# A change to a kernel

A Trainium2 kernel in raw Bass. Each change is traced through the code before it is run; then its result is given, and at the end why.

## The inputs

From the reference program:

~~~python
kernel_name = 'mk_seq_preln_d1_jaxref_r4_23bb2a'
~~~

The reference program's inputs, by name, type and shape:

~~~text
L0_attn_x: float32 [8, 512, 256]
L0_attn_Wq: float32 [256, 256]
L0_attn_bq: float32 [256]
L0_attn_Wk: float32 [256, 256]
L0_attn_bk: float32 [256]
L0_attn_Wv: float32 [256, 256]
L0_attn_bv: float32 [256]
L0_attn_Wo: float32 [256, 256]
L0_attn_bo: float32 [256]
L0_ffn_router_w: float32 [256, 8]
L0_ffn_router_b: float32 [8]
L0_ffn_w_c_fc: float32 [8, 256, 1024]
L0_ffn_b_c_fc: float32 [8, 1, 1024]
L0_ffn_w_gate: float32 [8, 256, 1024]
L0_ffn_b_gate: float32 [8, 1, 1024]
L0_ffn_w_c_proj: float32 [8, 1024, 256]
L0_ffn_b_c_proj: float32 [8, 1, 256]
~~~

## The kernel

This version passes the check below. Parts that the changes do not touch are left out, as marked.

~~~python
import concourse.bass as bass
from concourse import mybir
from contextlib import ExitStack
import numpy as np
F32 = mybir.dt.float32
F32R = mybir.dt.float32r
BF16 = mybir.dt.bfloat16
I32 = mybir.dt.int32
ALU = mybir.AluOpType
ACT = mybir.ActivationFunctionType
AXX = mybir.AxisListType.X
P = 128
BATCH, T, C = 8, 512, 256
TT = T // P
CK = C // P
HEADS, DH = 16, 16
GH = 4
NG = HEADS // GH
# ... lines 19 to 24 left out
E, K, HID = 8, 2, 1024
CAP = int(1.2 * K * T // E)
EROWS = BATCH * CAP
NSLOT = E * EROWS
# ... lines 29 to 43 left out
def wait(eng, sem, n):
    if isinstance(n, int) and n <= 0:
        return
    eng.wait_ge(sem, n)
# ... lines 48 to 51 left out
def there(b, first, last):
    return not isinstance(b, int) or first <= b <= last
# ... lines 54 to 58 left out
class Region:
    def __init__(self, nc, place):
        self.nc, (self.at, self.end) = nc, place
    def skip(self, size):
        self.at += size
    def take(self, name, shape, dt=F32):
        offset = self.at
        self.at += int(np.prod(shape[1:])) * (2 if dt == BF16 else 4)
        assert self.at <= self.end
        return self.nc.alloc_sbuf_tensor_at(name, shape, dt, offset=offset, align_bytes=4)[:]
# ... lines 69 to 73 left out
def attention_phase(nc, d, rt, block, outer):
    ctx = ExitStack()
    with ctx:
        def sb(name, shape, dt=F32):
            return ctx.enter_context(nc.sbuf_tensor(name, shape, dt))
        def sem(name):
            rt[name] = outer.enter_context(nc.semaphore(name))
            return rt[name]
        early, late, kept = (Region(nc, rt[name]) for name in ("early", "late", "kept"))
        rope_table = early.take("rope_table", [P, 2 * T])
        cos, sin = rope_table[:, COS:COS + T], rope_table[:, SIN:SIN + T]
        consts = kept.take("consts_sb", [P, NCONST - 2 * T])
# ... lines 86 to 91 left out
        tri_bf = kept.take("tri_bf", [P, P], BF16)
        ones_bf = kept.take("ones_bf", [P, P], BF16)
        zeros = early.take("zeros", [P, NSLOT * C // P // FILLS])
        wq = [early.take(f"wq_{part}", [P, CK, C], F32R) for part in ("hi", "lo")]
        wk = [early.take(f"wk_{part}", [P, CK, C], F32R) for part in ("hi", "lo")]
        wv = [early.take(f"wv_{part}", [P, CK, C], F32R) for part in ("hi", "lo")]
        wr = kept.take("wr", [P, CK, 32])
        bqk = sb("bqk", [P, 4])
        bv_all = sb("bv_all", [P, C])
        bo_all = kept.take("bo_all", [P, C])
        rb_all = kept.take("rb_all", [P, E])
        attn = late.take("attn", [P, TT, C])
        attnT = late.take("attnT", [P, CK, T])
        xr = late.take("xr", [P, TT, C])
        pv_sb = late.take("pv_sb", [P, T])
        wo = late.take("wo", [P, CK, C])
        hT = late.take("hT", [P, CK, T])
# ... lines 109 to 115 stand in the diff
        rs1 = sb("rs1", [P, 3, TT])
        xn = early.take("xn", [P, TT, C])
        xnT = [early.take(f"xnT_{part}", [P, CK, T], F32R) for part in ("hi", "lo")]
        qk_b = early.take("qk_b", [P, 2, T])
# ... lines 120 to 123 left out
        qst = sb("qst", [ROWS, NG, GH, T], F32R)
        kst = sb("kst", [ROWS, NG, GH, T], F32R)
# ... lines 126 to 128 left out
        rden = kept.take("rden", [P, TT, GH])
        stats2 = kept.take("stats2", [P, TT, 6])
        mv2 = kept.take("mv2", [P, TT, 2])
        rs2 = kept.take("rs2", [P, 3, TT])
        lgT = kept.take("lgT", [P, P])
        logits = kept.take("logits", [P, TT, E])
        top = kept.take("top", [P, 2, TT])
        picked = kept.take("picked", [P, 2, TT])
        eq = kept.take("eq", [P, TT, E])
        onehot = kept.take("onehot", [P, TT, K, E])
        onehot_bf = kept.take("onehot_bf", [P, TT, K, E], BF16)
        posm = kept.take("posm", [P, TT, K, E])
        pos = kept.take("pos", [P, TT, K])
# ... lines 142 to 148 stand in the diff
        pvb = ps[:, 6, :]
        misc = ps[:, 7, :]
        ld_const, ld_w = sem("ld_const"), sem("ld_w")
        ld_proj = [sem(f"ld_proj{i}") for i in range(3)]
        w_high = sem("w_high")
        ld_x, ld_xr, st_x1 = sem("ld_x"), sem("ld_xr"), sem("st_x1")
# ... lines 155 to 161 stand in the diff
        maxT_done, atT_done = sem("maxT_done"), sem("atT_done")
        xT_done, qk_done, v_done = sem("xT_done"), sem("qk_done"), sem("v_done")
        oT_done, o_done, hT_done = sem("oT_done"), sem("o_done"), sem("hT_done")
        lt_done, lg_done, pf_done = sem("lt_done"), sem("lg_done"), sem("pf_done")
# ... lines 166 to 171 left out
        mv1_done, mv2_done, xn_done, h_done = sem("mv1_done"), sem("mv2_done"), sem("xn_done"), sem("h_done")
# ... lines 173 to 176 left out
        dve_step, newton1, newton2 = sem("dve_step"), sem("newton1"), sem("newton2")
        hilo_half = sem("hilo_half")
        sp_passed, dve_passed, pool_passed = sem("sp_passed"), sem("dve_passed"), sem("pool_passed")
# ... lines 180 to 192 stand in the diff
        def bank_of(b, g, u):
            return ps[:, FIRST.index((g, u)), :] if isinstance(b, int) and b == -1 else misc
        def piece_there(b, g, kind):
            s = 4 * b + g
            return {
                "M": there(s, 1, 32) if isinstance(b, int) else True,
                "A": there(s, 3, 34) if isinstance(b, int) else True,
                "X": there(b, -1, 6), "Q": there(b, -1, 6), "V": there(b, -1, 6),
                "T": there(b, 1, 8), "O": there(b, 1, 8),
                "H": there(b, 2, 9), "L": there(b, 2, 9), "R": there(b, 2, 9), "F": there(b, 2, 9),
            }[kind]
        def freed(b, g, kind, n):
            return {
                "M": (negmax_out, 4 * b + g),
                "A": (at_out, 4 * b + g - 2),
                "X": (xl_out, 2 * b + 2 + n + 1),
                "Q": (qk_out, 4 * b + 4 + n + 1),
# ... lines 210 to 215 left out
                "F": (pf_out, b - 2 + 1),
            }[kind]
        def last_piece(b, g, u):
            if isinstance(b, int) and b == -1:
                return None
            keys = sorted(PIECES)
            at = keys.index((g, u))
            for back in range(1, 2 * len(keys)):
                k = at - back
                bb = b if k >= 0 else b - 1
                gg, uu = keys[k % len(keys)]
                kind, n = PIECES[gg, uu]
                if (not isinstance(bb, int) or bb >= -1) and piece_there(bb, gg, kind):
                    if isinstance(bb, int) and bb == -1 and kind not in "XQV":
                        continue
                    return freed(bb, gg, kind, n)
# ... lines 232 to 239 left out
        def in_pairs(bank):
            return ps[:, bank, :].rearrange("p (h k) -> p h k", h=2)
        def scores1(u, width):
# ... lines 243 to 248 stand in the diff
        @block.sync
        def _(sp):
            def load_x(b):
                wait(sp, xn_done, b)
                sp.dma_start(x_in[:], d["x"][bass.ts(b, T), :].rearrange("(t p) c -> p t c", p=P)).then_inc(ld_x, 16)
            def store_hilo(b, n):
                wait(sp, hilo_done, 4 * b + n + 1)
                dst = rt["qk"][b, n % 2, :, bass.ts(n // 2, P), :]
                sp.dma_start(dst.rearrange("h p t -> p h t"), hilo[:, n].bitcast(F32)).then_inc(st_hilo[n // 2], 16)
            def load_stack(b, g):
                wait_apart(sp, st_hilo[g // 2], 32 * (b + 1), sp_passed)
                wait_apart(sp, p2_done, TILES2 * (4 * b + g - 3), sp_passed)
                group = bass.ts(g, GH * DH)
# ... lines 262 to 275 left out
            def body_slot(b, g, u):
                if isinstance(b, int) and (b, g, u) in FIRST_LOAD_AT:
                    rt["load_first_weights"](sp, FIRST_LOAD_AT.index((b, g, u)))
                if u == 0 and g == 0 and there(b, 1, 6):
                    load_x(b + 1)
                if u == 0 and g < 3 and there(b, 1, 7):
# ... lines 282 to 288 stand in the diff
                    sp.dma_start(xr[:], d["x"][bass.ts(b - 1, T), :].rearrange("(t p) c -> p t c", p=P))\
                        .then_inc(ld_xr, 16)
                if (g, u) in ((1, 7), (2, 2), (2, 4), (3, 1)) and there(b, 0, 6):
                    store_hilo(b + 1, ((1, 7), (2, 2), (2, 4), (3, 1)).index((g, u)))
                if (g, u) == (3, 4) and there(b, 1, 8):
                    wait(sp, o_out, 2 * b)
                    sp.dma_start(rt["x1"][bass.ts(b - 1, T), :].rearrange("(t p) c -> p t c", p=P), x1[:])\
# ... lines 296 to 310 left out
            for g in range(1, NG):
# ... lines 312 to 320 left out
        def _(pe):
            mm = nc.tensor.matmul
            def free_banks(s, u, second):
                wait(pe, red_done, 8 * s + u - 1 if there(s, 0, 31) else 8 * 32)
# ... lines 325 to 335 left out
            def mask2(u):
                j = u // 2
                at = P * j - min(P * j, T - 2 * P)
# ... lines 339 to 379 left out
            def turn(dst, src_of, n):
                for k in range(n):
                    last = nc.tensor.transpose(dst[:, bass.ts(k, P)], src_of(k), ident)
                return last
            def piece(b, g, u):
# ... lines 385 to 387 left out
                s, misc = 4 * b + g, bank_of(b, g, u)
# ... lines 389 to 391 left out
                if kind == "M":
                    wait(pe, red_done, 8 * s)
                    nc.tensor.transpose(misc[0:TT * GH, 0:P], mx[:, (g - 1) % 2].rearrange("p h i -> p (h i)"), ident)\
                        .then_inc(maxT_done, 1)
                elif kind == "A":
                    wait(pe, pv_out, s - 2)
                    turn(misc, lambda k: pv_sb[:, bass.ts(k, P)], TT).then_inc(atT_done, 1)
                elif kind == "X":
                    wait(pe, xn_done, b + 2)
                    turn(misc, lambda k: xn[:, k, bass.ts(n, P)], TT).then_inc(xT_done, 1)
                elif kind == "Q":
                    wait(pe, xl_out, 2 * (b + 2))
                    product3(nc, misc, [([w[:, c, bass.ts(n // 2, P)] for w in (wq, wk)[n % 2]], [x[:, c, :] for x in xnT])
                                   for c in range(CK)]).then_inc(qk_done, 1)
                elif kind == "V":
                    for k in range(2):
                        last = product3(nc, misc[:, bass.ts(k, C)],
                                       [([x[:, c, bass.ts(2 * n + k, P)] for x in xnT], [w[:, c, :] for w in wv])
                                        for c in range(CK)])
                    last.then_inc(v_done, 1)
                elif kind == "T":
                    wait(pe, at_out, 4 * b)
                    turn(misc, lambda k: attn[:, k, bass.ts(n, P)], TT).then_inc(oT_done, 1)
                elif kind == "O":
                    wait(pe, oT_out, 2 * b)
                    for k in range(2):
                        for c in range(CK):
                            last = mm(misc[:, bass.ts(k, C)], attnT[:, c, bass.ts(2 * n + k, P)], wo[:, c, :],
                                      start=(c == 0), stop=(c == CK - 1))
# ... lines 421 to 427 stand in the diff
                        for k in range(TT):
                            last = mm(misc[32 * k:32 * k + 32, 0:P], wr[:, c, :], hT[:, c, bass.ts(k, P)],
                                      start=(c == 0), stop=(c == CK - 1))
                    last.then_inc(lt_done, 1)
                elif kind == "R":
                    wait(pe, lt_out, b - 1)
                    turn(misc, lambda k: lgT[:], 1).then_inc(lg_done, 1)
                elif kind == "F":
                    wait(pe, oh_done, b - 1)
                    out = misc[:, 0:TT * K * E].rearrange("p (t k e) -> p t k e", t=TT, k=K)
                    flat = misc[:, 0:TT * K * E]
                    mm(flat, tri_bf[:], onehot_bf[:].rearrange("p t k e -> p (t k e)"), start=True, stop=False)
                    for j in range(TT - 1):
                        mm(out[:, j + 1:TT].rearrange("p t k e -> p t (k e)"), ones_bf[:],
                           onehot_bf[:, j].rearrange("p k e -> p (k e)")
                           .rearrange("p (a n) -> p a n", a=1).to_broadcast([P, TT - 1 - j, K * E]),
# ... lines 444 to 448 left out
            def body(b):
                for g in range(4):
                    s = 4 * b + g
                    for u in range(SLOTS):
                        if (g, u) not in before_late(b):
                            continue
                        first, second = there(b, 0, 7), not isinstance(b, int) or 0 <= s - 2 <= 31
# ... lines 456 to 475 left out
            for g, u in FIRST:
                if PIECES[g, u][0] != "X":
                    pe.wait_ge(w_split, {("Q", 0): 1, ("Q", 1): 2, ("Q", 2): 1, ("Q", 3): 2}.get(PIECES[g, u], 3))
# ... lines 479 to 491 left out
        def _(act):
            A = nc.scalar.activation
            def exps(t, u):
                j, pr = u // 2, u % 2
                q0 = min(P * j, T - 2 * P)
                if u >= PAIRED:
# ... lines 498 to 500 left out
                    A(probs[j][:, 2 * pr:2 * pr + 2, :],
# ... lines 502 to 504 left out
                for hh in range(2):
# ... lines 506 to 508 left out
                    A(probs[j][:, 2 * pr + hh, :], ps[:, banks2(u)[hh], P * j - q0:T - q0], ACT.Exp,
                      scale=float(DH) ** -0.5).then_inc(exp_done, 1)
            def max_out(b, g):
                s = 4 * b + g
                wait(act, maxT_done, s)
                wait(act, p2_done, TILES2 * (s - 3) + 1)
# ... lines 515 to 521 stand in the diff
                    wait(act, atT_done, s - 3)
                    A(pv_sb[:], pvb, ACT.Copy).then_inc(pv_out, 1)
                if (g, u) in ((0, 7), (1, 0)) and piece_there(b, g, "X"):
                    n = g
                    wait(act, xT_done, 2 * b + 2 + n + 1)
                    wait(act, v_done, 2 * (b + 1))
                    A(xnT[0][:, n, :], bank_of(b, 0, 6 + n), ACT.Copy).then_inc(xT_out, 1)
                if (g, u - 1) in Q_AT and piece_there(b, g, "Q"):
                    n = Q_AT.index((g, u - 1))
# ... lines 531 to 534 left out
                    A(qk_b[:, n % 2, :], bank_of(b, g, u - 1), ACT.Identity, bias=bqk[:, part:part + 1])\
                        .then_inc(qk_out, 1)
                if (g, u) in ((2, 6), (2, 7)) and piece_there(b, g, "T"):
# ... lines 538 to 540 left out
                    A(attnT[:, n, :], misc, ACT.Copy).then_inc(oT_out, 1)
                if (g, u) in ((0, 2), (0, 3)) and there(b, 2, 9):
                    n = u - 2
                    wait(act, hT_done, 2 * (b - 2) + n + 1)
                    A(hT[:, n, :], misc, ACT.Copy).then_inc(hT_out, 1)
                if (g, u) == (0, 5) and there(b, 2, 9):
                    wait(act, lt_done, b - 1)
                    A(lgT[:], misc[:, 0:P], ACT.Copy).then_inc(lt_out, 1)
                if (g, u) == (1, 4) and there(b, 2, 9):
                    wait(act, dlt_done, b - 1)
                    A(ex[:], dlt[:], ACT.Exp).then_inc(ex_done, 1)
# ... lines 552 to 556 left out
            for n in range(CK):
                act.dma_start(bqk[:, n:n + 1], d["bq"][bass.ts(n, P)].rearrange("(p a) -> p a", a=1)).then_inc(ld_w, 16)
# ... lines 559 to 566 left out
            for i, (raw_w, w) in enumerate(((raw_q, wq), (raw_k, wk), (raw_v, wv))):
                act.wait_ge(ld_proj[i], 16)
                A(w[0], raw_w, ACT.Copy).then_inc(w_high, 1)
# ... lines 570 to 572 left out
            def first_hi(n):
                act.wait_ge(rope_done, n + 1)
                A(hilo[:, n, 0, :], rope_s[:, n % 2, :], ACT.Copy).then_inc(hilo_half, 1)
# ... lines 576 to 588 left out
        def _(dve):
# ... lines 590 to 609 left out
            def normalise(dst, src, mv, rs, done):
                for k in range(TT):
                    ins = V.tensor_scalar(dst[:, k, :], src[:, k, :], mv[:, k, 0:1], rs[:, 1, k:k + 1],
                                          ALU.subtract, ALU.mult)
                ins.then_inc(done, 1)
# ... lines 615 to 621 left out
            def route(chain, b, part):
                if part == 0:
                    wait(dve, lg_done, b - 1)
                    V.tensor_tensor(logits[:], misc[:, 0:P].rearrange("p (t r) -> p t r", t=TT)[:, :, 0:E],
                                    rb_all[:].unsqueeze(1).to_broadcast([P, TT, E]), ALU.add).then_inc(lg_out, 1)
# ... lines 627 to 631 left out
                chain(V.scalar_tensor_tensor(logits[:], onehot[:, :, 0, :], -3e38, logits[:], ALU.mult, ALU.add))
# ... lines 633 to 635 left out
            def probabilities(chain, b):
                wait(dve, ex_done, b - 1)
                pr = rt["prob"][:, bass.ts(b - 2, TT * K)].rearrange("p (t k) -> p t k", k=K)
                chain(V.tensor_scalar(dlt[:], ex[:], 1.0, None, ALU.add))
# ... lines 640 to 642 left out
            def slots(chain, b, part):
                if part == 0:
                    wait(dve, pf_done, b - 1)
                    V.tensor_tensor(posm[:], misc[:, 0:TT * K * E].rearrange("p (t k e) -> p t k e", t=TT, k=K),
                                    onehot[:], ALU.mult).then_inc(pf_out, 1)
                    return
                dve.wait_ge(pf_out, b - 1)
                chain(V.reduce_sum(pos[:], posm[:], AXX))
                chain(V.tensor_scalar(over[:], pos[:], float(CAP - 1), float(NSLOT), ALU.is_gt, ALU.mult))
                chain(V.tensor_scalar(pos[:], pos[:], float(CAP - 1), base[:, 0:1], ALU.min, ALU.add))
# ... lines 653 to 659 stand in the diff
                s = 4 * b + g
                if u == 4 and piece_there(b, g, "A"):
                    at = misc.rearrange("p (t h r) -> p t h r", t=TT, h=GH)
                    wait(dve, atT_done, s - 2)
                    chain(V.reciprocal(rden[:], at[:, :, :, DH]))
# ... lines 665 to 667 left out
                    V.tensor_tensor(attn[:, :, g3 * GH * DH:(g3 + 1) * GH * DH].rearrange("p t (h r) -> p t h r", h=GH),
                                    at[:, :, :, 0:DH], rden[:].unsqueeze(3).to_broadcast([P, TT, GH, DH]),
                                    ALU.mult).then_inc(at_out, 1)
                if (g, u) in ((0, 7), (1, 0)) and there(b, -1, 6):
# ... lines 672 to 676 left out
                if (g, u - 1) in V_AT and there(b, -1, 6):
                    n = V_AT.index((g, u - 1))
                    wait(dve, v_done, 2 * b + 2 + n + 1)
                    wait(dve, pv_done, 16 * b)
                    V.tensor_tensor(v_sb[:, (b + 1) % 2, 2 * n:2 * n + 2, :, 0:DH],
                                    bank_of(b, g, u - 1).rearrange("p (k h r) -> p k h r", k=2, h=HEADS),
                                    bv_all[:].rearrange("p (a h r) -> p a h r", a=1, h=HEADS).to_broadcast([P, 2, HEADS, DH]),
                                    ALU.add).then_inc(v_out, 1)
                if (g, u) in ((3, 2), (3, 3)) and piece_there(b, g, "O"):
# ... lines 686 to 689 left out
                    V.tensor_tensor(x1[:, 2 * n:2 * n + 2, :], misc.rearrange("p (k c) -> p k c", k=2),
                                    xr[:, 2 * n:2 * n + 2, :], ALU.add).then_inc(o_out, 1)
                if (g, u) == (1, 6) and there(b, 2, 9):
                    slots(chain, b, 0)
                if (g, u) in ((0, 6), (1, 1), (1, 2)) and there(b, 2, 9):
                    route(chain, b, ((0, 6), (1, 1), (1, 2)).index((g, u)))
                if there(b, 0, 7):
# ... lines 697 to 703 left out
                if (g, u) == (0, 0) and there(b, -1, 6):
                    wait(dve, ld_x, 16 * (b + 2))
                    layer_stats(chain, x_in, stats1, mv1, mv1_done)
                if (g, u) == (0, 5) and there(b, -1, 6):
                    wait(dve, rs1_done, b + 2)
                    wait(dve, xT_done, 2 * (b + 1))
# ... lines 710 to 716 stand in the diff
                    wait_apart(dve, qk_out, 4 * b + 4 + n + 1, dve_passed)
                    wait_apart(dve, hilo_done, 4 * b + 4 + n - 1, dve_passed)
                    chain(V.stream_shuffle(rope_s[:, n % 2, :], qk_b[:, n % 2, :], [i ^ GH for i in range(32)]))
                    V.tensor_tensor(rope_s[:, n % 2, :], rope_s[:, n % 2, :], sin, ALU.mult).then_inc(sin_done, 1)
                if (g, u) in ((1, 4), (1, 7), (2, 1), (2, 7)) and there(b, -1, 6):
                    n = ((1, 4), (1, 7), (2, 1), (2, 7)).index((g, u))
                    wait(dve, sin_done, 4 * b + 4 + n + 1)
                    wait(dve, cos_done, 4 * b + 4 + n + 1)
                    V.tensor_tensor(rope_s[:, n % 2, :], rope_c[:, n % 2, :], rope_s[:, n % 2, :], ALU.add)\
                        .then_inc(rope_done, 1)
                if (g, u) == (3, 3) and piece_there(b, g, "O"):
                    wait(dve, o_out, 2 * b)
# ... lines 729 to 737 stand in the diff
                    body_slot(chain, b, g, u)
                    if isinstance(b, int) and (b, g, u) in FIRST_SPLIT_AT:
                        rt["split_first_hi"](dve, FIRST_SPLIT_AT.index((b, g, u)))
                return chain if not there(b, -1, 7) else chain.k
# ... lines 742 to 787 left out
        def _(pool):
            G = nc.gpsimd
            def rsqrt(before, mv, rs, done, newton_step):
# ... lines 791 to 796 left out
                step(G.tensor_scalar(v, mv[:, :, 1], EPS, None, ALU.add))
                step(G.tensor_scalar(y.bitcast(I32), v.bitcast(I32), -0.5, RSQRT_MAGIC, ALU.mult, ALU.add))
                for it in range(3):
                    step(G.tensor_tensor(a, y, y, ALU.mult))
                    step(G.tensor_tensor(a, a, v, ALU.mult))
                    step(G.tensor_scalar(a, a, -0.5, 1.5, ALU.mult, ALU.add))
# ... lines 803 to 809 stand in the diff
                if (g, u) == (0, 1) and there(b, -1, 6):
                    wait(pool, mv1_done, b + 2)
                    wait_apart(pool, xn_done, b + 1, pool_passed)
                    rsqrt(b + 1, mv1, rs1, rs1_done, newton1)
                if (g, u) == (3, 4) and there(b, 1, 8):
                    wait(pool, mv2_done, b)
                    wait_apart(pool, h_done, b - 1, pool_passed)
                    rsqrt(b - 1, mv2, rs2, rs2_done, newton2)
                if (g, u - 1) in Q_AT and there(b, -1, 6):
                    n = Q_AT.index((g, u - 1))
                    wait(pool, qk_out, 4 * b + 4 + n + 1)
                    wait(pool, rope_done, 4 * b + 4 + n - 1)
                    G.tensor_tensor(rope_c[:, n % 2, :], qk_b[:, n % 2, :], cos, ALU.mult).then_inc(cos_done, 1)
                first = isinstance(b, int) and b == -1
                if (g, u) in ((1, 5), (2, 2)) and first:
                    n = ((1, 5), (2, 2)).index((g, u)) * 2
                    pool.wait_ge(hilo_half, n + 1)
                    wait(pool, hilo_done, n)
                    G.tensor_tensor(hilo[:, n, 1, :], rope_s[:, n % 2, :], hilo[:, n, 0, :].bitcast(F32),
                                    ALU.subtract).then_inc(hilo_done, 1)
                if (g, u) in ((1, 5), (2, 0), (2, 2), (2, 7)) and not first and there(b, 0, 6):
                    n = ((1, 5), (2, 0), (2, 2), (2, 7)).index((g, u))
                    wait(pool, rope_done, 4 * b + 4 + n + 1)
                    wait_apart(pool, st_hilo[n // 2], 32 * (b + 1), pool_passed)
                    G.tensor_scalar(hilo[:, n, 0, :], rope_s[:, n % 2, :], 1.0, 0.0, ALU.mult, ALU.add)\
                        .then_inc(hilo_half, 1)
                    pool.wait_ge(hilo_half, 4 * b + 4 + n + 1)
                    G.tensor_tensor(hilo[:, n, 1, :], rope_s[:, n % 2, :], hilo[:, n, 0, :].bitcast(F32),
                                    ALU.subtract).then_inc(hilo_done, 1)
                if (g, u) == (2, 1) and there(b, 1, 8):
# ... lines 840 to 854 stand in the diff
                pool.dma_start(flat[:, bass.ts(n, zeros.shape[1])], zeros[:]).then_inc(st_zero, 16)
            def body(b):
                for n, (g, u) in enumerate(before_late(b)):
                    body_slot(b, g, u)
                    if isinstance(b, int) and b < 2 and n % 5 == 3 and n < 30:
                        fill(6 * b + n // 5)
                    if isinstance(b, int) and (b, g, u) in FIRST_SPLIT_AT:
                        rt["split_first_lo"](pool, FIRST_SPLIT_AT.index((b, g, u)))
            pool.dma_start(kst[ZROW:ROWS].rearrange("r g h t -> r (g h t)"),
                          d["rows"][1:2].bitcast(F32R).to_broadcast([2, NG * GH * T])).then_inc(ld_ones, 16)
            pool.dma_start(qst[ZROW:MROW].rearrange("r g h t -> r (g h t)"), d["rows"][0:1].bitcast(F32R))\
                .then_inc(ld_ones, 16)
            G.memset(zeros[:], 0.0).then_inc(z_ready, 1)
# ... lines 868 to 871 left out
            pool.wait_ge(st_zero, 16 * FILLS)
# ... lines 873 to 877 left out
def channel_order(a):
    return a.reshape(*a.shape[:-1], NG, GH, DH).swapaxes(-1, -2).reshape(a.shape)
# ... lines 880 to 894 left out
def first_weights(nc, d, rt, outer):
    def sem(name):
        rt[name] = outer.enter_context(nc.semaphore(name))
        return rt[name]
# ... lines 899 to 907 left out
    def load_first_weights(sp, part):
        if part == 0:
            sp.wait_ge(rt["xn_done"], BATCH)
            sp.wait_ge(rt["v_done"], 2 * BATCH)
            sp.wait_ge(rt["v_out"], 2 * BATCH)
            sp.wait_ge(rt["st_zero"], 16 * FILLS)
            for c in range(CK):
                sp.wait_ge(rt[f"st_hilo{c}"], 32 * BATCH)
# ... lines 916 to 926 left out
    rt.update(load_weights=load_weights, load_first_weights=load_first_weights,
              split_first_hi=split_first_hi, split_first_lo=split_first_lo)
# ... lines 929 to 938 left out
def expert_phase(nc, d, rt, block):
    FULL = 3 * P
    BLK = ((0, FULL), (FULL, FULL), (2 * FULL, EROWS - 2 * FULL))
    WMAX = BLK[2][1]
    RING = 12
# ... lines 944 to 949 left out
    with ctx:
        def sb(name, shape, dt=F32):
            return ctx.enter_context(nc.sbuf_tensor(name, shape, dt))
        def sem(name):
            return ctx.enter_context(nc.semaphore(name))
# ... lines 955 to 982 left out
        NB = TT * K
# ... lines 984 to 994 left out
        got_low, got_high = ([sem(f"got_{kind}{b}") for b in range(BATCH)] for kind in ("low", "high"))
# ... lines 996 to 1027 left out
        def slots_at(name, e, off, size):
            return rt[name][bass.ds(e * EROWS + off, size), :]
# ... lines 1030 to 1033 left out
        def late_slots(engine, e, c):
            if isinstance(e, int) and e == 0:
                for at in LATE_SLOTS[engine].get(c, ()):
                    rt["late_slot"][engine](*at)
        @block.sync
        def _(sp):
            def load_rows(e, n, par):
                off, width = BLK[n]
                full = width // P
                sp.dma_start(rows[:, par, 0:full], slots_at("tok", e, off, full * P).rearrange("(k p) c -> p k c", p=P))\
                    .then_inc(ld_rows[par], 16)
                if width % P:
                    sp.dma_start(rows[0:width % P, par, full], slots_at("tok", e, off + full * P, width % P))\
                        .then_inc(ld_tail, 16)
            def load_bias(e, epar):
                sp.dma_start(b_proj[:, epar, :], d["bp"][e].to_broadcast([P, C])).then_inc(ld_bp[epar], 16)
            def store(e, n):
                for k, size in tiles(n):
                    q = TB[n] + k
                    wait(sp, tile_out, NTE * e + q + 1)
                    sp.dma_start(slots_at("o", e, BLK[n][0] + P * k, size), o_sb[0:size, q % OB, :]).then_inc(st_o[q % OB], 16)
            def body(half, par):
                e = 2 * half + par
                for n in range(3):
# ... lines 1058 to 1065 left out
                        rt["load_weights"](sp, e + 1, n, 1 - par)
                    e0, n0 = step_of(e, n - 1)
                    if real(e0):
                        store(e0, n0)
# ... lines 1070 to 1081 stand in the diff
            load_bias(0, 0)
            experts(sp, body)
            store(LAST, 2)
            for stored in st_o:
                sp.wait_ge(stored, 16 * NTE // OB * E)
            for stored in st_y:
                sp.wait_ge(stored, 16 * BATCH // len(y))
            sp.wait_ge(rt["st_x1"], 16 * BATCH)
        @block.tensor
        def _(pe):
            mm = nc.tensor.matmul
            def turn(e, half, epar, n, c):
                par = side(epar, n)
                if c == 0:
                    pe.wait_ge(ld_rows[par], 16 * nth_rows(half, epar, n) + 16)
                    if n == 2:
                        pe.wait_ge(ld_tail, 16 * e + 16)
                if not (isinstance(e, int) and 3 * e + n < 1):
                    pe.wait_ge(xl_done, 2 * (3 * e + n - 1) + c + 1)
                for k, size in tiles(n):
                    last = nc.tensor.transpose(ps[:, TURN + c, P * k:P * k + size], rows[0:size, par, k, bass.ts(c, P)],
                                               ident[0:size, 0:size])
                last.then_inc(turned, 1)
            def up(e, n, par, hc):
# ... lines 1106 to 1111 left out
                for kind, bank, free, done in ((0, FC, fc_out, fc_done), (1, GATE, gated_done, gate_done)):
# ... lines 1113 to 1115 left out
                    product3(nc, ps[:, bank + hc % 2, 0:width],
                            [([w_[:, c, bass.ts(hc, P)] for w_ in w], [x[:, sd, c, 0:width] for x in (xh, xl)])
                             for c in range(CK)]).then_inc(done, 1)
            def project(e, n, par):
                if n == 0:
                    pe.wait_ge(w_ready, 3 * e + 3)
                    if isinstance(e, int) and e == 0:
                        pe.wait_ge(rt["pv_out"], NG * BATCH)
                        pe.wait_ge(rt["pf_out"], BATCH)
# ... lines 1125 to 1166 left out
        def _(act):
            A = nc.scalar.activation
            def silu(e, n, hc):
# ... lines 1170 to 1177 left out
                A(hid[:, hc % 2, 0:width], gated[:, hc % 2, 0:width], ACT.Silu).then_inc(hid_done, 1)
            def batch_rows(name, b):
                return name[bass.ts(b, T), :].rearrange("(t p) c -> p t c", p=P)
            def load_y(b):
                if b == 0:
                    act.wait_ge(w_ready, 3 * E)
                    act.wait_ge(rt["st_x1"], 16 * BATCH)
                if b >= len(y):
                    act.wait_ge(st_y[b % len(y)], 16)
                act.dma_start(y[b % len(y)], batch_rows(rt["x1"], b)).then_inc(ld_y[b % len(y)], 16)
# ... lines 1188 to 1225 left out
        def _(dve):
# ... lines 1227 to 1238 left out
            def hid_lo(n, hc):
                u = 8 * (3 * LAST + n) + hc
                n, hc = (n, hc) if hc >= 0 else (n - 1, HK - 1)
                width, at = BLK[n][1], (8 * n + hc) % RING
# ... lines 1243 to 1246 left out
            def sort_entries():
# ... lines 1248 to 1254 left out
                V.tensor_scalar(in_turn[:, 0], in_turn[:, 1], -1.0, 1.0, ALU.mult, ALU.add).then_inc(sort_step, 1)
                dve.wait_ge(sort_step, 3)
                for k in range(2):
# ... lines 1258 to 1260 left out
                    V.tensor_tensor(share[:, k], share[:, k], part[:], ALU.add).then_inc(sort_step, 1)
# ... lines 1262 to 1275 left out
            def tiles_out(e, half, n, par):
                if n == 0:
                    dve.wait_ge(ld_bp[par], 16 * half + 16)
                for k, size in tiles(n):
# ... lines 1280 to 1285 left out
                    V.tensor_tensor(o_sb[0:size, q % OB, :], ps[0:size, PROJ + q % 2, 0:C], b_proj[0:size, par, :],
                                    ALU.add).then_inc(tile_out, 1)
            def body(half, par):
                e = 2 * half + par
                for n in range(3):
                    width = BLK[n][1]
                    for hc in range(HK):
# ... lines 1293 to 1297 left out
                        V.scalar_tensor_tensor(gated[:, hc % 2, 0:width], ps[:, GATE + hc % 2, 0:width],
                                               b_gate[:, e, hc:hc + 1], fc[:, hc % 2, 0:width],
                                               ALU.add, ALU.mult).then_inc(gated_done, 1)
# ... lines 1301 to 1323 left out
        def _(pool):
            G = nc.gpsimd
            def hid_lo(e, n, hc):
# ... lines 1327 to 1330 left out
                width, at = BLK[n][1], (8 * n + hc) % RING
                pool.wait_ge(ah_done, u + 1)
                G.tensor_tensor(al[:, at, 0:width], hid[:, hc % 2, 0:width], ah[:, at, 0:width].bitcast(F32),
                                ALU.subtract).then_inc(al_done, 1)
            def body(half, par):
# ... lines 1336 to 1339 left out
                for n in range(3):
                    for hc in range(HK):
# ... lines 1342 to 1344 left out
                        if ahead:
                            if isinstance(e, int) and e == 0:
                                if (n, hc) == (0, 0):
                                    pool.wait_ge(rt["pv_done"], 4 * NG * BATCH)
                                if (n, hc) == (1, 0):
                                    pool.wait_ge(rt["o_out"], 2 * BATCH)
# ... lines 1351 to 1358 stand in the diff
                                    pool.wait_ge(gate_done, 24 * e)
                                if n == 2 and not (isinstance(e, int) and e < 1):
                                    pool.wait_ge(proj_done, NTE * e)
                                if not isinstance(e, int):
                                    pool.sem_inc(pool_passed, 1)
                            G.tensor_scalar(w_hi[1 - par][n][:, cols], src, 1.0, 0.0, ALU.mult, ALU.add)\
                                .then_inc(w_split, 1)
                        hid_lo(e, n, hc - 1)
                        if ahead:
                            pool.wait_ge(w_split, 8 * (3 * e + n) + hc + 1)
                            ins = G.tensor_tensor(w_lo[1 - par][n][:, cols], src,
# ... lines 1370 to 1379 left out
            def gather(b, k):
# ... lines 1381 to 1388 left out
                for t in range(TT):
                    col = b * TT + t
                    G.indirect_dma_start(
                        out=buf[:, t, :], out_offset=None, in_=rt["o"][0:there_now],
                        in_offset=bass.IndirectOffsetOnAxis(ap=row_of[:, k, col:col + 1], axis=0),
                        bounds_check=there_now - 1, oob_is_err=False).then_inc((got_low, got_high)[k][b], 16)
# ... lines 1395 to 1403 left out
def build(nc, d):
    ctx = ExitStack()
    with ctx:
        def dram(name, shape):
            return nc.dram_tensor(name, shape, F32, kind="Internal").ap()
        rt = {
# ... lines 1410 to 1418 left out
            "ps": ctx.enter_context(nc.psum_tensor("ps", [P, 8, T], F32)),
# ... lines 1420 to 1455 left out
~~~

## The check

Each version is built for the chip and then run in the instruction-level simulator with its race detector on. The run must end, and the outputs must be finite and agree with the reference within bounds. A version can fail by a data race, a semaphore race, a deadlock, NaN or inf, wrong values, a read of memory that it has not written, or a refusal by the build. The simulator fills memory that was never written with NaN and refuses most reads of bytes that still belong to an earlier tile.

## Change 1, to the kernel above

~~~diff
--- before.py
+++ after.py
@@ -109,7 +109,7 @@
         x1 = late.take("x1", [P, TT, C])
         raw_q, raw_k = (late.take(f"raw_{side}", [P, CK, C]) for side in "qk")
         raw_v = Region(nc, (late.at, late.end)).take("raw_v", [P, CK, C])
-        hn = late.take("hn", [P, TT, C])
+        hn = Region(nc, (late.at - 4 * CK * C * 2, late.end)).take("hn", [P, 2, TT, C])
         x_in = early.take("x_in", [P, TT, C])
         stats1 = sb("stats1", [P, TT, 6])
         mv1 = sb("mv1", [P, TT, 2])
@@ -142,7 +142,7 @@
         over = kept.take("over", [P, TT, K])
         slot_f = kept.take("slot_f", [P, TT, K])
         base = kept.take("base", [P, 1])
-        put_at = kept.take("put_at", [P, TT * K], I32)
+        put_at = kept.take("put_at", [P, 2, TT * K], I32)
         dlt = kept.take("dlt", [P, TT])
         ex = kept.take("ex", [P, TT])
         ps = rt["ps"]
@@ -155,7 +155,8 @@
         st_hilo = [sem(f"st_hilo{c}") for c in range(CK)]
         ld_stack = [sem(f"ld_stack{g}") for g in range(NG)]
         ld_max = sem("ld_max")
-        st_zero, st_tok = sem("st_zero"), sem("st_tok")
+        st_zero = sem("st_zero")
+        st_tok = rt["st_tok"] = [sem(f"st_tok{i}") for i in range(2)]
         made, z_ready = sem("made"), sem("z_ready")
         ld_ones, wr_set = sem("ld_ones"), sem("wr_set")
         p1_done, p2_done, pv_done = sem("p1_done"), sem("p2_done"), sem("pv_done")
@@ -180,13 +181,14 @@
         PIECES = {
             (0, 0): ("M", 0), (0, 1): ("H", 0), (0, 2): ("H", 1), (0, 3): ("A", 0), (0, 4): ("L", 0), (0, 5): ("R", 0),
             (0, 6): ("X", 0), (0, 7): ("X", 1),
-            (1, 0): ("M", 0), (1, 1): ("Q", 0), (1, 3): ("A", 0), (1, 4): ("Q", 1), (1, 5): ("F", 0),
+            (1, 1): ("Q", 0), (1, 2): ("M", 0), (1, 3): ("A", 0), (1, 4): ("Q", 1), (1, 5): ("F", 0),
             (1, 6): ("Q", 2),
-            (2, 0): ("M", 0), (2, 1): ("Q", 3), (2, 3): ("A", 0), (2, 4): ("V", 0), (2, 5): ("T", 0),
+            (2, 1): ("Q", 3), (2, 2): ("M", 0), (2, 3): ("A", 0), (2, 4): ("V", 0), (2, 5): ("T", 0),
             (2, 6): ("T", 1),
             (3, 0): ("M", 0), (3, 1): ("O", 0), (3, 2): ("O", 1), (3, 3): ("A", 0),
             (3, 5): ("V", 1),
         }
+        M_AT = tuple(next(u for gg, u in PIECES if gg == g and PIECES[gg, u][0] == "M") for g in range(NG))
         V_AT = ((2, 4), (3, 5))
         Q_AT = ((1, 1), (1, 4), (1, 6), (2, 1))
         FIRST = [at for at in sorted(PIECES) if PIECES[at][0] in "XQV"]
@@ -243,6 +245,10 @@
             if u >= PAIRED:
                 return [ps[:, bank, 0:width] for bank in banks1(u)]
             return [in_pairs(banks1(u)[0])[:, hh, 0:width] for hh in range(2)]
+        def slots_at(b):
+            return (3, 1) if b < BATCH else (2, 1)
+        def scatters_at(b):
+            return ((3, 2), (3, 3), (3, 6), (3, 7)) if b < BATCH else ((2, 1), (2, 3), (2, 4), (2, 6))
         def before_late(b):
             return [(g, u) for g in range(NG) for u in range(SLOTS)
                     if not (isinstance(b, int) and b == BATCH) or (g, u) < LATE_FROM]
@@ -282,7 +288,7 @@
                     load_stack(b, g + 1)
                 if u == 0 and g == 3 and there(b, 0, 6):
                     load_stack(b + 1, 0)
-                if u == 1 and piece_there(b, g, "M"):
+                if u == M_AT[g] + 1 and piece_there(b, g, "M"):
                     send_max(b, g)
                 if (g, u) == (1, 4) and there(b, 1, 8):
                     wait(sp, o_out, 2 * (b - 1))
@@ -421,7 +427,7 @@
                     last.then_inc(o_done, 1)
                 elif kind == "H":
                     wait(pe, h_done, b - 1)
-                    turn(misc, lambda k: hn[:, k, bass.ts(n, P)], TT).then_inc(hT_done, 1)
+                    turn(misc, lambda k: hn[:, b % 2, k, bass.ts(n, P)], TT).then_inc(hT_done, 1)
                 elif kind == "L":
                     wait(pe, hT_out, 2 * (b - 1))
                     for c in range(CK):
@@ -515,7 +521,7 @@
                 A(negmax[:, (g - 1) % 2, :], misc[0:TT * GH, 0:P], ACT.Copy, scale=-1.0).then_inc(negmax_out, 1)
             def body_slot(b, g, u):
                 s = 4 * b + g
-                if u == 1 and piece_there(b, g, "M"):
+                if u == M_AT[g] + 1 and piece_there(b, g, "M"):
                     max_out(b, g)
                 if u == 2 and (not isinstance(b, int) or 0 <= s - 3 <= 31):
                     wait(act, pv_done, 4 * (s - 2))
@@ -653,7 +659,8 @@
                 chain(V.scalar_tensor_tensor(slot_f[:], picked[:].rearrange("p k t -> p t k"), -float(EROWS),
                                              pos[:], ALU.mult, ALU.add))
                 chain(V.tensor_copy(rt["slot"][:, bass.ts(b - 2, TT * K)], slot_f[:].rearrange("p t k -> p (t k)")))
-                V.tensor_tensor(put_at[:].rearrange("p (t k) -> p t k", k=K), slot_f[:], over[:], ALU.add)\
+                wait(dve, st_tok[b % 2], 16 * 8 * ((b - 2) // 2))
+                V.tensor_tensor(put_at[:, b % 2].rearrange("p (t k) -> p t k", k=K), slot_f[:], over[:], ALU.add)\
                     .then_inc(put_done, 1)
                 chain(V.tensor_scalar(base[:], base[:], float(CAP), None, ALU.add))
             def body_slot(chain, b, g, u):
@@ -710,7 +717,7 @@
                     normalise(xn, x_in, mv1, rs1, xn_done)
                 if (g, u) == (2, 6) and there(b, 2, 9):
                     probabilities(chain, b)
-                if (g, u) == (2, 1) and there(b, 2, 9):
+                if (g, u) == slots_at(b) and there(b, 2, 9):
                     slots(chain, b, 1)
                 if (g, u) in ((1, 3), (1, 6), (2, 0), (2, 5)) and there(b, -1, 6):
                     n = ((1, 3), (1, 6), (2, 0), (2, 5)).index((g, u))
@@ -729,9 +736,9 @@
                     layer_stats(chain, x1, stats2, mv2, mv2_done)
                 if (g, u) == (3, 7) and piece_there(b, g, "O"):
                     wait(dve, rs2_done, b)
-                    wait(dve, st_tok, 16 * 8 * (b - 1))
-                    wait(dve, hT_done, 2 * (b - 1))
-                    normalise(hn, x1, mv2, rs2, h_done)
+                    wait(dve, st_tok[(b - 1) % 2], 16 * 8 * ((b - 1) // 2))
+                    wait(dve, hT_done, 2 * (b - 2))
+                    normalise(hn[:, (b - 1) % 2], x1, mv2, rs2, h_done)
             def body(b):
                 chain = Chain(b)
                 for g, u in before_late(b):
@@ -803,7 +810,6 @@
                     if it < 2:
                         step(G.tensor_tensor(y, y, a, ALU.mult))
                 G.tensor_tensor(y, y, a, ALU.mult).then_inc(done, 1)
-            SCATTER_AT = ((2, 1), (2, 3), (2, 4), (2, 6))
             NEWTON = 13
             def body_slot(b, g, u):
                 s = 4 * b + g
@@ -840,15 +846,15 @@
                     wait(pool, ld_xr, 16 * b)
                     G.tensor_tensor(xr[:], xr[:], bo_all[:].unsqueeze(1).to_broadcast([P, TT, C]), ALU.add)\
                         .then_inc(xr_done, 1)
-                if (g, u) in SCATTER_AT and there(b, 2, 9):
+                if (g, u) in scatters_at(b) and there(b, 2, 9):
                     for n in range(2):
-                        scatter(b, 2 * SCATTER_AT.index((g, u)) + n)
+                        scatter(b, 2 * scatters_at(b).index((g, u)) + n)
             def scatter(b, n):
                 if n == 0:
                     wait_apart(pool, put_done, b - 1, pool_passed)
-                G.indirect_dma_start(out=rt["tok"], out_offset=bass.IndirectOffsetOnAxis(ap=put_at[:, n:n + 1], axis=0),
-                                     in_=hn[:, n // K, :], in_offset=None, bounds_check=NSLOT - 1, oob_is_err=False)\
-                    .then_inc(st_tok, 16)
+                G.indirect_dma_start(out=rt["tok"], out_offset=bass.IndirectOffsetOnAxis(ap=put_at[:, b % 2, n:n + 1], axis=0),
+                                     in_=hn[:, b % 2, n // K, :], in_offset=None, bounds_check=NSLOT - 1, oob_is_err=False)\
+                    .then_inc(st_tok[b % 2], 16)
             def fill(n):
                 flat = rt["tok"].rearrange("n c -> (n c)").rearrange("(p x) -> p x", p=P)
                 pool.wait_ge(z_ready, 1)
@@ -1070,12 +1076,14 @@
                     late_slots("sp", e, 8 * n + HK - 1)
                     if last_rows:
                         sp.wait_ge(turned, 2)
-                        sp.wait_ge(rt["st_tok"], 16 * NB * BATCH)
+                        for landed in rt["st_tok"]:
+                            sp.wait_ge(landed, 16 * NB * BATCH // 2)
                         load_rows(e2, n2, side(par, n + 1))
                     if n == 0 and real(e + 1):
                         load_bias(e + 1, 1 - par)
             sp.wait_ge(rt["pv_done"], 4 * NG * BATCH)
-            sp.wait_ge(rt["h_done"], BATCH - 1)
+            for landed in rt["st_tok"]:
+                sp.wait_ge(landed, 16 * NB * (BATCH // 2 - 1))
             load_rows(0, 0, 0)
             sp.dma_start(b_fc[:], d["bf"]).then_inc(ld_once, 16)
             sp.dma_start(b_gate[:], d["bg"]).then_inc(ld_once, 16)
@@ -1351,8 +1359,8 @@
                                 if (n, hc) == (2, 0):
                                     pool.wait_ge(rt["lt_done"], BATCH)
                                     pool.wait_ge(rt["st_x1"], 16 * BATCH)
-                                if (n, hc) == (2, 4):
-                                    pool.wait_ge(rt["st_tok"], 16 * NB * BATCH)
+                                    for landed in rt["st_tok"]:
+                                        pool.wait_ge(landed, 16 * NB * BATCH // 2)
                             if hc == 0:
                                 pool.wait_ge(ld_raw[(3 * (1 - par) + n) % 2], 16 * nth_weights(half + par, 1 - par, n) + 16)
                                 if n < 2 and not (isinstance(e, int) and e < 1):
~~~

### Trace

**1. The diff, hunk by hunk.**
- `hn` becomes `[P, 2, TT, C]`, placed at `late.at - 4 * CK * C * 2`; `late.at` no longer advances for it.
- `put_at` becomes `[P, 2, TT * K]`.
- `st_tok` becomes a list of two semaphores.
- `PIECES` moves "M" from (1,0) and (2,0) to (1,2) and (2,2), PSUM bank 7; `M_AT` is new.
- `slots_at` and `scatters_at` are new: late slots for b < 8, the old ones otherwise.
- SP `send_max` and ACT `max_out` move to `M_AT[g] + 1`.
- PE "H" reads `hn[:, b % 2]`.
- DVE `slots` waits `st_tok[b % 2]` and writes `put_at[:, b % 2]`; part 1 moves to `slots_at(b)`.
- DVE `normalise` has new waits and writes `hn[:, (b - 1) % 2]`.
- Pool `scatter` uses the parity halves and the parity semaphore.
- SP expert waits are per semaphore, and the `h_done` wait goes.
- The Pool `st_tok` wait moves from (2,4) to (2,0).

**2. Place of `hn`.** `raw_q` and `raw_k` take 2 * 256 * 4 = 2048 bytes each. The subtraction is 4 * 2 * 256 * 2 = 4096, so `hn` starts at `raw_q`. Its size is 2 * 4 * 256 * 4 = 8192, ending 4096 past `late.at`, exactly where the old one ended. Does a later `late.take` now fall on it? The printed later takes are `early` or `kept`; lines 120 to 123 and 126 to 128 are left out. `put_at` grows by 32 bytes in `kept`, and the remaining room is not printed.

**3. Raw weights under `hn`.** Half 0 covers `raw_q` and `raw_k`; half 1 covers `raw_v` and 2048 bytes more. The first write is `normalise` at b = 1, (3,7). Before that PE has passed `pe.wait_ge(w_split, ...)` for the first Q and V pieces, with values up to 3. The DVE write depends on `o_out`, which descends from those products. The raw reads therefore precede it.

**4. Halves of `hn`.** At iteration b, `normalise` writes half (b-1)%2 with batch b-1. PE "H" and the scatters read it at iteration b+1, from half (b+1)%2, the same half. By hand: b = 1 writes 0, read at 2; b = 2 writes 1, read at 3; b = 8 writes 1, read at 9.

**5. Reuse of a half.** Its previous contents were read at iteration b-1. H at iteration b' raises `hT_done` to 2 * (b'-1), so 2 * (b-2) is the required count. Scatters give 8 * 16 = 128 per iteration of one parity, starting at 2 or 3. `16 * 8 * ((b - 1) // 2)`: b = 2 gives 0; b = 3 gives 128 on semaphore 0, from iteration 2; b = 4 gives 128 on semaphore 1, from iteration 3; b = 8 gives 384 on semaphore 1, from 3, 5 and 7. Each is the full count, which the Trainium skill's DMA page requires before data counts as landed.

**6. Reuse of `put_at`.** `wait(dve, st_tok[b % 2], 16 * 8 * ((b - 2) // 2))`: b = 2 and 3 give 0; b = 4 gives 128, from iteration 2; b = 9 gives 384, from 3, 5 and 7. The half was last read by iteration b-2's scatters, so it is free.

**7. Can another DMA's increments meet these waits?** The skill warns about two DMAs in flight on one semaphore. Iteration b's scatters wait `put_done` at b-1, and that increment follows the DVE wait for all earlier scatters of the parity. No increment past 128 * k can arrive before 128 * k is complete. The eight within one iteration are only waited on as a whole.

**8. Moved `slots` part 1.** At (3,1) it reads `posm`, `picked` and `base`. `posm` is written at (1,6); `picked` by `route` by (1,2). The next writers come in the next iteration on the same queue. `base` is updated only here. Pool then waits `put_done` at (3,2). Pool's rsqrt at (3,4) waits `mv2_done`, which DVE reaches after (3,1); DVE's `rs2_done` wait comes at (3,7). No circle appears.

**9. Moved "M".** At (1,2) PE takes bank 7 after Q0 of (1,1), which ACT empties at (1,2) with `qk_out`; `last_piece` gives that wait. ACT empties M at (1,3), and PE's A at (1,3) waits `negmax_out` = 4b+g. At (2,2) the predecessor is Q3, emptied at (2,2). This is the same rhythm as H, H, A in (0,1) to (0,3). `mx` of parity (g-1)%2 is next written one group later; those reduction waits are in left-out lines.

**10. Final waits.** Totals: four iterations per parity, 4 * 128 = 512, and `16 * NB * BATCH // 2` = 16 * 8 * 8 // 2 = 512. The first SP wait is 16 * 8 * 3 = 384 on both: iterations 2 to 7, batches 0 to 5. The removed `h_done` at 7 implied the old `st_tok` of 128 * 6, the same six batches. CAP = 153, so rows 0 to 767 end in batch 5 (765 to 917). The cover is equal.

**11. Pool wait at (2,0).** `hn` now begins 4096 lower, so the wait must come earlier, and it does. `lt_done` at 8 implies the last H reads are finished. Could Pool wait for scatters of b = 9 that it issues itself later? `LATE_SLOTS` is left out. Its scatters must already feed SP's load of the last rows, whose turning precedes block 2's products, so an issue before chunk 16 is likely but not shown.

**12. Type of `b`.** `st_tok[b % 2]` indexes a Python list, and `b < BATCH` is a Python test. Every older use guards with `isinstance(b, int)`, and `wait_apart` suits register values. If any attention body is traced with a register `b`, the list index cannot work and the build stops. The loop lines (873 to 877 and their counterparts) are left out. Printed lines allow either form; this is the largest open risk.

**13. Weighing.** Every count, parity and byte range that is printed agrees. The open points are the unseen loop form (a build refusal), then the unseen late schedule (a deadlock). The riskiest new access is `normalise` into the reused half of `hn`, closed by `wait(dve, st_tok[(b - 1) % 2], 16 * 8 * ((b - 1) // 2))` with `wait(dve, hT_done, 2 * (b - 2))`. The forecast is a pass, with the build refusal as the main alternative.

Verdict before the run: it passes the check (chance of passing: 64 in 100).

### Result

The version passed the check. It also gave the right result on a Trainium2 chip.

## Why change 1 passed

A near version failed with a semaphore race:

~~~text
SemaphoreRace: DVE (I-7017) waits for semaphore $121 st_tok >= 128, which can be met by Pool (I-8203) (incremented it to 16), Pool (I-8206) (incremented it to 32), Pool (I-8209) (incremented it to 48), Pool (I-8212) (incremented it to 64), Pool (I-8244) (incremented it to 80), Pool (I-8247) (incremented it to 96), Pool (I-8250) (incremented it to 112), Pool (I-8253) (incremented it to 128) and also by Pool (I-8320) (incremented it to 144), Pool (I-8323) (incremented it to 160), Pool (I-8326) (incremented it to 176), Pool (I-8329) (incremented it to 192), Pool (I-8361) (incremented it to 208), Pool (I-8364) (incremented it to 224), Pool (I-8367) (incremented it to 240), Pool (I-8370) (increme [cut]
~~~

From that version to this one (the hunks that bear on the fault; 2 others are left out):

~~~diff
--- before.py
+++ after.py
@@ -156,5 +156,6 @@
         ld_stack = [sem(f"ld_stack{g}") for g in range(NG)]
         ld_max = sem("ld_max")
-        st_zero, st_tok = sem("st_zero"), sem("st_tok")
+        st_zero = sem("st_zero")
+        st_tok = rt["st_tok"] = [sem(f"st_tok{i}") for i in range(2)]
         made, z_ready = sem("made"), sem("z_ready")
         ld_ones, wr_set = sem("ld_ones"), sem("wr_set")
@@ -659,5 +660,5 @@
                                              pos[:], ALU.mult, ALU.add))
                 chain(V.tensor_copy(rt["slot"][:, bass.ts(b - 2, TT * K)], slot_f[:].rearrange("p t k -> p (t k)")))
-                wait(dve, st_tok, 16 * 8 * (b - 3))
+                wait(dve, st_tok[b % 2], 16 * 8 * ((b - 2) // 2))
                 V.tensor_tensor(put_at[:, b % 2].rearrange("p (t k) -> p t k", k=K), slot_f[:], over[:], ALU.add)\
                     .then_inc(put_done, 1)
@@ -736,5 +737,5 @@
                 if (g, u) == (3, 7) and piece_there(b, g, "O"):
                     wait(dve, rs2_done, b)
-                    wait(dve, st_tok, 16 * 8 * (b - 2))
+                    wait(dve, st_tok[(b - 1) % 2], 16 * 8 * ((b - 1) // 2))
                     wait(dve, hT_done, 2 * (b - 2))
                     normalise(hn[:, (b - 1) % 2], x1, mv2, rs2, h_done)
@@ -854,5 +855,5 @@
                 G.indirect_dma_start(out=rt["tok"], out_offset=bass.IndirectOffsetOnAxis(ap=put_at[:, b % 2, n:n + 1], axis=0),
                                      in_=hn[:, b % 2, n // K, :], in_offset=None, bounds_check=NSLOT - 1, oob_is_err=False)\
-                    .then_inc(st_tok, 16)
+                    .then_inc(st_tok[b % 2], 16)
             def fill(n):
                 flat = rt["tok"].rearrange("n c -> (n c)").rearrange("(p x) -> p x", p=P)
~~~

The riskiest point is the `st_tok` count. Two halves of `hn` let the scatters of iteration 3 start while those of iteration 2 are still landing.

In the near version all of them added to one semaphore. DVE's wait for 128, likely `16 * 8 * (b - 2)` at b = 3 (`16 * 8 * (b - 3)` at b = 4 gives 128 too), meant the eight scatters of iteration 2. The message lists increments to 16 through 128, and "also by" later ones from 144. These are likely iteration 3's, which no printed wait on iteration 2's scatters held back. The checker's message reports it as a race that different increments can meet one wait. The Trainium skill's DMA page gives the chip's reason: with two DMAs in flight on one semaphore, early engine completions of the later one can fill the count.

Here `.then_inc(st_tok[b % 2], 16)` gives neighbouring iterations different semaphores. On one semaphore, iteration 4's scatters wait for `put_done`, which DVE raises only after `wait(dve, st_tok[b % 2], 16 * 8 * ((b - 2) // 2))`, 128 at b = 4. The increments to 128 are therefore complete before any larger one can start. The wait before `normalise` stands earlier in DVE's order: at b = 3 it asks semaphore 0 for 128, which only iteration 2 can supply.

The trace in hindsight. Step 7 decided it: it asks whether another scatter's increments can meet the wait and closes that with the chain through `put_done`. Steps 5 and 6 recount correctly: b = 8 and b = 9 both give 384 on semaphore 1, from iterations 3, 5 and 7.

Step 12 is too wide: "Every older use guards with `isinstance(b, int)`". The printed `load_y` has `if b == 0`, `if b >= len(y)` and `y[b % len(y)]` with no guard, though in the expert phase.

Step 11 rested on the unprinted `LATE_SLOTS`, step 12 on unprinted loop lines, and step 2 on unprinted room and takes. The pass settles these doubts for this version: the build accepted it and nothing deadlocked.

To carry over. When a buffer is doubled so that the DMAs of two iterations can be in flight together, check that each wait's semaphore receives no increment from the later iteration until the waited count is complete; here a semaphore per half and a gate before its reuse ensure that.
